# A change to a kernel

A Trainium2 kernel in raw Bass. Each change is traced through the code before it is run; then its result is given, and at the end why.

## The inputs

The reference program's inputs, by name, type and shape:

~~~text
L0_attn_a_X: float32 [4, 512, 128]
L0_attn_a_W_Q: float32 [128, 128]
L0_attn_a_W_K: float32 [128, 128]
L0_attn_a_W_V: float32 [128, 128]
L0_attn_b_time_maa_x: float32 [128]
L0_attn_b_time_maa: float32 [4, 1, 1, 128]
L0_attn_b_maa_w1: float32 [128, 128]
L0_attn_b_maa_w2: float32 [4, 32, 128]
L0_attn_b_decay_w1: float32 [64, 128]
L0_attn_b_decay_w2: float32 [64, 128]
L0_attn_b_aaa_w1: float32 [16, 128]
L0_attn_b_aaa_w2: float32 [16, 128]
L0_attn_b_kkk_w1: float32 [16, 128]
L0_attn_b_kkk_w2: float32 [16, 128]
L0_attn_b_gate_w1: float32 [128, 128]
L0_attn_b_gate_w2: float32 [128, 128]
L0_attn_b_ma_w1: float32 [16, 128]
L0_attn_b_ma_w2: float32 [16, 128]
L0_attn_b_mk_w1: float32 [16, 128]
L0_attn_b_mk_w2: float32 [16, 128]
L0_attn_b_time_decay: float32 [128]
L0_attn_b_time_faaaa: float32 [128]
L0_attn_b_time_aaaaa: float32 [128]
L0_attn_b_time_misc_a: float32 [128]
L0_attn_b_time_misc_k: float32 [128]
L0_attn_b_Wr: float32 [128, 128]
L0_attn_b_Wk: float32 [128, 128]
L0_attn_b_Wv: float32 [128, 128]
L0_attn_b_Wo: float32 [128, 128]
L0_attn_b_ln_w: float32 [128]
L0_attn_b_ln_b: float32 [128]
L0_ffn_Wqkv: float32 [6, 128, 3072]
L0_ffn_q_scale: float32 [6, 64]
L0_ffn_k_scale: float32 [6, 64]
L0_ffn_Wo: float32 [6, 1024, 128]
L0_ffn_ln_g: float32 [6, 128]
L0_ffn_ln_b: float32 [6, 128]
L0_ffn_W1: float32 [6, 128, 682]
L0_ffn_b1: float32 [6, 682]
L0_ffn_W2: float32 [6, 341, 128]
L0_ffn_b2: float32 [6, 128]
~~~

## The kernel

This version passes the check below. Parts that the changes do not touch are left out, as marked.

~~~python
from collections import namedtuple
from contextlib import ExitStack
import numpy as np
import concourse.bass as bass
from concourse import mybir
F32 = mybir.dt.float32
I32 = mybir.dt.int32
ALU = mybir.AluOpType
ACT = mybir.ActivationFunctionType
AX = mybir.AxisListType
P = 128
DIM = 128
BATCH, SEQ = 4, 512
EPS = 1e-5
LOWEST = -3.0e38
DEPTH, HEADS, HD, WINDOW = 6, 16, 64, 32
INNER = HEADS * HD
PAIRS = HEADS // 2
HID = DIM * 4 * 2 // 3
TILES = DEPTH * BATCH * SEQ // P
N_CONSTS = 9
# ... lines 22 to 24 left out
def retention(nc, shared, ins, x_dram, tables, scales):
    x, ident = shared["x"], shared["ident"]
    with ExitStack() as ctx:
        def sb(name, shape):
            return ctx.enter_context(nc.sbuf_tensor("ret_" + name, shape, F32))
        def sem(name):
            return ctx.enter_context(nc.semaphore("ret_" + name))
# ... lines 32 to 36 left out
        mhalf = sb("mhalf", [P, 4])
        stats = sb("stats", [P, 16, 6])
        meanvar = sb("meanvar", [P, 16, 2])
        rstd = sb("rstd", [P, 16])
# ... lines 41 to 44 left out
        k_t = sb("k_t", [P, 2, SEQ])
# ... lines 46 to 55 left out
        consts_set, stats_set, var_set, rstd_set = sem("consts_set"), sem("stats_set"), sem("var_set"), sem("rstd_set")
# ... lines 57 to 61 left out
        pe_pt, pt_set, pe_o, x_set = sem("pe_pt"), sem("pt_set"), sem("pe_o"), sem("x_set")
        block = ctx.enter_context(nc.Block())
# ... lines 64 to 66 left out
        def _(sp):
            load_x(sp, 0)
            sp.dma_start(ident[:, :], tables["ident"]).then_inc(w_in, 16)
            sp.dma_start(w[:, :, :], ins["table_ret_w"]).then_inc(w_in, 16)
            sp.dma_start(xpos[:, :, :], ins["table_xpos"]).then_inc(xpos_in, 16)
            for b in range(1, BATCH):
                load_x(sp, b)
            sp.dma_start(decay[:, :], ins["table_decay"]).then_inc(decay_in, 16)
            sp.dma_start(base[:, :, :, :], tables["rot"]).then_inc(rest_in, 16)
            for n in range(2):
                sp.dma_start(qk_scale[:, n, :, :], scales[n].partition_broadcast(P)).then_inc(rest_in, 16)
            sp.dma_start(shared["mask"][:, :], tables["mask"]).then_inc(rest_in, 16)
            sp.wait_ge(rest_in, 64)
        @block.tensor
        def _(pe):
            def turn_in(b):
                pe.wait_ge(xn_set, b + 1)
                if b:
                    pe.wait_ge(rotated, 4 * b - 1)
                for T in range(4):
                    last = pe.transpose(banks[0][:, T * P:(T + 1) * P], x_n[:, b % 2, T, :], ident[:, :])
                last.then_inc(pe_x, 1)
# ... lines 89 to 121 left out
            def weigh(n):
                pe.wait_ge(pt_set, n + 1)
                pe.wait_ge(v_set, n // 4 + 1)
                if n:
                    pe.wait_ge(x_set, n)
# ... lines 127 to 155 left out
        def _(act):
            def keep_x(b):
                act.wait_ge(pe_x, b + 1)
                if b > 1:
                    act.wait_ge(pe_v, b - 1)
                act.copy(x_t[:, b % 2, :], banks[0][:, :]).then_inc(xt_set, 1)
            def keep_v(b):
                act.wait_ge(pe_v, b + 1)
                if b > 1:
                    act.wait_ge(pe_o, 4 * (b - 1))
                act.copy(v[:, b % 2, :, :], banks[2][:, :].rearrange("p (t d) -> p t d", t=4)).then_inc(v_set, 1)
            act.preload_act_table_set(TABLE)
            keep_x(0)
            keep_v(0)
            for n in range(RET_TILES + 1):
                b, i = n // 4 + 1, n % 4
                if n:
                    act.wait_ge(pe_pt, n)
                    if n > 2:
                        act.wait_ge(pe_o, n - 2)
                    act.copy(p_t[:, (n - 1) % 2, :], banks[5 + (n - 1) % 2][:, :]).then_inc(pt_set, 1)
                if n < RET_TILES:
                    act.wait_ge(max_set, n + 1)
                    if n >= 2:
                        act.wait_ge(prob_set, n - 1)
                    act.activation(e[:, n % 2, :], banks[3 + n % 2][:, :], ACT.Exp, bias=neg_max[:, n:n + 1],
                                   accum_out=row_sum[:, n:n + 1]).then_inc(e_set, 1)
                if b < BATCH and i == 0:
                    keep_x(b)
                if b < BATCH and i == 3:
                    keep_v(b)
        @block.vector
        def _(dve):
            def statistics(b):
                dve.wait_ge(x_in[b], 16)
                for T in range(4):
                    n = 4 * b + T
                    dve.bn_stats(stats[:, n, :], x[:, n, :]).then_inc(stats_set, 1)
                    dve.wait_ge(stats_set, 2 * n + 1)
                    dve.bn_aggr(meanvar[:, n, :], stats[:, n, :]).then_inc(stats_set, 1)
            def normed(b):
                dve.wait_ge(rstd_set, b + 1)
                if b > 1:
                    dve.wait_ge(pe_x, b - 1)
                for T in range(4):
                    n = 4 * b + T
                    last = dve.tensor_scalar(x_n[:, b % 2, T, :], x[:, n, :], meanvar[:, n, 0:1], rstd[:, n:n + 1],
                                             ALU.subtract, ALU.mult)
                last.then_inc(xn_set, 1)
# ... lines 205 to 220 left out
            def output(n):
                dve.wait_ge(pe_o, n + 1)
                dve.tensor_tensor(x[:, n, :], banks[7][:, 0:DIM], x[:, n, :], ALU.add).then_inc(x_set, 1)
            dve.memset(mhalf[:, :], -0.5).then_inc(consts_set, 1)
# ... lines 225 to 262 left out
        def _(pool):
            def inverse_std(b):
                rows = slice(4 * b, 4 * b + 4)
                pool.wait_ge(consts_set, 1)
                pool.wait_ge(stats_set, 8 * b + 8)
                pool.tensor_scalar(rstd[:, rows], meanvar[:, rows, 1], EPS, 1.0, ALU.add, ALU.mult).then_inc(var_set, 1)
                pool.wait_ge(var_set, b + 1)
                pool.tensor_tensor(rstd[:, rows], rstd[:, rows], mhalf[:, :], ALU.pow).then_inc(rstd_set, 1)
            def join(b, i, to):
                pool.wait_ge(rotated, 4 * b + i + 2)
                if b > 1:
                    pool.wait_ge(pe_s, 4 * (b - 1))
                pool.tensor_tensor(to[:, b % 2, :], turned[:, i, :], turned[:, i + 1, :], ALU.add).then_inc(joined, 1)
            inverse_std(0)
            join(0, 0, q_t)
            join(0, 2, k_t)
            for b in range(1, BATCH):
                inverse_std(b)
            for b in range(1, BATCH):
                join(b, 0, q_t)
                join(b, 2, k_t)
CHUNKS = ("k0", "q0", "k1", "q1")
PARTS = {"k0": 0, "q0": 1, "k1": 2, "q1": 3, "v0": 4, "v1": 5}
GROUPS = TILES // 4
NAMES = (
    "staged", "proj_v0", "proj_v1", "v_out0", "v_out1", "scored", "masked0", "masked1", "off0", "off1",
    "exped0", "exped1", "summed_p0", "summed_p1", "inv0", "inv1", "prob0", "prob1", "pe_pt0", "pe_pt1", "pt_set0", "pt_set1", "weighed0", "weighed1",
# ... lines 290 to 292 left out
    "hid0", "hid1", "hid2", "pe_down", "x_set",
) + tuple(f"{kind}_{c}" for kind in ("proj", "rotated", "squared", "summed", "roped", "united", "turned", "kept")
# ... lines 295 to 300 stand in the diff
    with ExitStack() as ctx:
        def sb(name, shape):
            return ctx.enter_context(nc.sbuf_tensor(shared["tag"] + name, shape, F32))
        def ps(name):
            return ctx.enter_context(nc.psum_tensor(shared["tag"] + name, [P, 512], F32))
# ... lines 306 to 309 left out
        vec = sb("vec", [P, 2, 9])
        center_m = sb("center_m", [P, P])
        mean_m = sb("mean_m", [P, P])
        eps = sb("eps", [P, 1])
        shift_back = sb("shift_back", [P, 1])
        mhalf = sb("mhalf", [P, 16])
        stats = sb("stats", [P, 16, 6])
        meanvar = sb("meanvar", [P, 16, 2])
        rstd = sb("rstd", [P, 16])
        xst = sb("xst", [P, BATCH, SEQ + 4])
# ... lines 320 to 329 left out
        k_t = sb("k_t", [P, PAIRS, WINDOW + SEQ])
        v_nat = sb("v_nat", [P, 2, 2, 8, HD])
        v_w = sb("v_w", [P, 2, 4, 8, HD])
        s_m = sb("s_m", [P, 2, 2, 8, 2 * WINDOW])
# ... lines 334 to 343 left out
        work = [ps(f"work{n}") for n in range(4)]
        bank_s = [ps("bank_s0"), ps("bank_s1")]
        bank_o = ctx.enter_context(nc.psum_tensor(shared["tag"] + "bank_o", [P, 2, 512], F32))
        done, passed = shared["done"], shared["passed"]
        loads = shared["loads"]
        qkv_in, wo_in, mlp_in = loads["qkv"], loads["wo"], loads["mlp"]
        v_in = [loads["v0"], loads["v1"]]
        run = shared["run"]
        tile0, group0, layer0 = run * TILES, run * GROUPS, run * DEPTH
# ... lines 353 to 359 stand in the diff
            "t_q0": (3, 3, 1, 1),
            "t_k0": (0, 0, 2, 2),
# ... lines 362 to 366 left out
            "wo": (1, 3, 3, 2),
# ... lines 368 to 380 left out
        FIRST_IN, LAST_IN, LAST_UNIT, FIRST_PV, LAST_PV = "k0", "v1", "k1", 0, 1
        def wait(eng, name, tile):
            if isinstance(tile, int) and not 0 <= tile < TILES:
                return
            eng.wait_ge(done[name], tile + (tile0 + 1))
        def wait_group(eng, name, group):
            group = group.number if isinstance(group, Group) else group
            if isinstance(group, int) and not 0 <= group < GROUPS:
                return
            eng.wait_ge(done[name], group + (group0 + 1))
        def wait_x(eng, group):
            if isinstance(group, int) and not -BATCH <= group < GROUPS:
                return
            eng.wait_ge(done["x_set"], group + (x0 + 1))
# ... lines 395 to 399 left out
        def live_group(group):
            group = group.number if isinstance(group, Group) else group
            return not isinstance(group, int) or 0 <= group < GROUPS
# ... lines 403 to 415 left out
        block = ctx.enter_context(nc.Block())
        @block.sync
        def _(sp):
# ... lines 419 to 422 left out
            def load_wo(layer):
                sp.dma_start(w_o[:, layer % 2, :, :], w["wo"][layer]).then_inc(wo_in, 16)
            def load_mlp(layer):
# ... lines 426 to 428 left out
                sp.dma_start(vec[:, half, :], w["vec"][layer]).then_inc(mlp_in, 16)
# ... lines 430 to 446 left out
            def layer_loads(layer, first, last):
                for n in range(16):
                    spread_values(layer, n)
                    if not last:
# ... lines 451 to 457 left out
                        if n == 11:
                            sp.wait_ge(mlp_in, 48 * layer + 48 * (layer0 + 1))
                            apart(sp, layer)
                            if not first:
                                sp.wait_ge(done["x_set"], 4 * layer + x0)
                                apart(sp, layer)
                            load_mlp(layer + 1)
                        if n == 0:
                            sp.wait_ge(qkv_in, 256 * layer + 256 * (layer0 + 1))
                            apart(sp, layer)
                            if not first:
# ... lines 469 to 477 left out
            sp.wait_ge(consts_set, N_CONSTS * (run + 1))
# ... lines 479 to 481 left out
            layer_loads(DEPTH - 1, False, True)
            sp.wait_ge(wo_in, 16 * (layer0 + DEPTH))
# ... lines 484 to 489 stand in the diff
                if not live(t):
                    return
# ... lines 492 to 496 left out
                pe.matmul(bank[:, :], xs[:, T, :], w_qkv[:, g.half, col:col + 512], start=True, stop=True
                          ).then_inc(done["proj_" + c], 1)
            def turn(t, T, g, c, bank):
# ... lines 500 to 502 left out
                for n in range(4):
                    last = pe.transpose(bank[:, P * n:P * (n + 1)], roped[:, CHUNKS.index(c), T % 2, P * n:P * (n + 1)],
                                        ident[:, :])
                last.then_inc(done["turned_" + c], 1)
            def scores(t, T, g, part):
# ... lines 508 to 512 left out
                for hp in range(4 * part, 4 * part + 4):
                    for j in range(2):
                        rows = slice(64 * j, 64 * j + 64)
                        for n in range(4):
                            key = P * T + WINDOW * n
                            last = pe.matmul(bank_s[j][WINDOW * n:WINDOW * (n + 1), 64 * hp:64 * hp + 64],
# ... lines 519 to 529 left out
            def weigh(t, T, g, j):
# ... lines 531 to 533 left out
                if j == FIRST_PV:
                    pe.wait_ge(v_in[T % 2], (2 * g.number + (tile0 // 2 + T // 2 + 1)) * 160)
# ... lines 536 to 546 left out
            def project_out(t, T, g, bank):
# ... lines 548 to 553 left out
                for n in range(PAIRS):
                    last = pe.matmul(bank[:, 0:P], w_o[:, g.half, n, :], o_t[:, T % 2, n, :], start=n == 0, stop=n == PAIRS - 1)
                last.then_inc(done["pe_wo"], 1)
            def center(g, bank):
                if not live_group(g):
                    return
                wait(pe, "mid_set", 4 * g.number + 3)
                pe.matmul(bank[:, :], center_m[:, :], mshift[:, g.pair, 0:SEQ], start=True, stop=True
                          ).then_inc(done["pe_center"], 1)
            def variance(g, bank):
                if not live_group(g):
                    return
                wait_group(pe, "center_sq", g)
                pe.matmul(bank[:, :], mean_m[:, :], c_sq[:, :], start=True, stop=True).then_inc(done["pe_var"], 1)
            def up(g, kind, k, bank):
                if not live_group(g):
# ... lines 570 to 572 left out
                pe.matmul(bank[0:n, :], w_1[:, g.half, 3 * (kind == "lin") + k, 0:n], x_c[:, :], start=True, stop=True
                          ).then_inc(done[f"pe_{kind}{k}"], 1)
            def down(g, bank):
                if not live_group(g):
                    return
                for k in range(3):
                    wait_group(pe, f"hid{k}", g)
# ... lines 580 to 587 stand in the diff
                    wait(pe, "squared_k1", N - 3)
                    project(*at(5), "v1", work[(1 + row) % 4])
                    wait(pe, "ot_set0", N - 7)
                    weigh(*at(7), 1)
                    wait_group(pe, "gelu0", G - 3)
# ... lines 593 to 622 left out
                elif T == 1:
                    wait(pe, "squared_k1", N - 3)
                    project(*at(3), "q1", work[(3 + row) % 4])
                    wait_group(pe, "gelu2", G - 3)
                    up(of(3), "gate", 1, work[(0 + row) % 4])
                    wait(pe, "v_out0", N - 5)
                    project(*at(5), "v1", work[(1 + row) % 4])
                    wait(pe, "ot_set0", N - 7)
                    weigh(*at(7), 1)
                    wait_group(pe, "hid0", G - 3)
# ... lines 633 to 635 left out
                    wait_group(pe, "gelu1", G - 3)
# ... lines 637 to 654 left out
                    project(*at(2), "k1", work[(3 + row) % 4])
                    wait(pe, "pt_set0", N - 6)
                    project(*at(4), "v0", work[(0 + row) % 4])
# ... lines 658 to 663 stand in the diff
                    wait(pe, "squared_k1", N - 3)
                    project(*at(5), "v1", work[(3 + row) % 4])
                    wait(pe, "ot_set0", N - 7)
# ... lines 667 to 669 left out
                    wait_group(pe, "hid2", G - 3)
                    turn(*at(4), "k0", work[(1 + row) % 4])
                    wait(pe, "squared_q1", N - 3)
# ... lines 673 to 678 stand in the diff
                    project(*at(2), "k0", work[(1 + row) % 4])
                    wait(pe, "pt_set1", N - 6)
                    project(*at(2), "q0", work[(2 + row) % 4])
                    wait(pe, "masked1", N - 5)
                    scores(*at(4), 0)
                    wait_group(pe, "hid1", G - 3)
# ... lines 685 to 696 left out
                    project(*at(4), "v0", work[(0 + row) % 4])
                    scores(*at(4), 1)
                elif T == 3:
# ... lines 700 to 703 left out
                    wait_group(pe, "center_set", G - 2)
                    project(*at(5), "v1", work[(3 + row) % 4])
# ... lines 706 to 711 left out
                    wait_group(pe, "std_read", G - 2)
# ... lines 713 to 718 left out
                    project(*at(2), "k0", work[(1 + row) % 4])
                    wait(pe, "pt_set1", N - 6)
                    project(*at(2), "q0", work[(2 + row) % 4])
                    wait(pe, "masked1", N - 5)
                    scores(*at(4), 0)
                    wait_x(pe, G - 3)
                    turn_probs(*at(6), 0, work[(3 + row) % 4])
                    wait(pe, "kept_q1", N - 4)
                    project_out(*at(7), work[(0 + row) % 4])
                    wait(pe, "ot_set1", N - 7)
                    weigh(*at(6), 0)
# ... lines 730 to 733 left out
                    wait(pe, "pt_set0", N - 6)
                    up(of(2), "gate", 0, work[(3 + row) % 4])
# ... lines 736 to 756 stand in the diff
                if not live(t):
                    return
# ... lines 759 to 764 left out
            def guess(t, T, g):
# ... lines 766 to 769 left out
                act.activation(y_n[:, :], ssq[:, T % 2, :, :].rearrange("p c h -> p (c h)"), ACT.Ln,
                               scale=float(2 ** RSQRT_SHIFT)).then_inc(done["log_set"], 1)
                wait(act, "log_set", t)
                act.activation(y_n[:, :], y_n[:, :], ACT.Exp, bias=shift_back[:, :], scale=-0.5
                               ).then_inc(done["guessed"], 1)
            def keep(t, T, g, c):
# ... lines 776 to 780 left out
                if c[0] == "k":
                    wait(act, "scored", t - 3)
                    out = k_t[:, hp:hp + 4, WINDOW + P * T:WINDOW + P * (T + 1)]
# ... lines 784 to 786 left out
                act.copy(out, src).then_inc(done["kept_" + c], 1)
            def values_out(t, T, g, gp):
# ... lines 789 to 791 left out
                if live(t - 1):
                    act.wait_ge(v_in[(T - 1) % 2], (2 * g.number + (tile0 // 2 + (T - 1) // 2 + 1)) * 160)
# ... lines 794 to 822 left out
            def center_out(g):
                if not live_group(g):
                    return
                wait_group(act, "pe_center", g)
                for k in range(3):
                    wait_group(act, f"pe_gate{k}", g.number - 1)
                    wait_group(act, f"pe_lin{k}", g.number - 1)
                act.copy(x_c[:, :], work[(BANK["ct"] + g.row) % 4][:, :]).then_inc(done["center_set"], 1)
            def inv_std(g):
                if not live_group(g):
                    return
                wait_group(act, "pe_var", g)
                wait_group(act, "xn_set", g.number - 1)
                act.activation(std[:, :], work[(BANK["va"] + g.row) % 4][:, :], ACT.Ln, bias=eps[:, :]).then_inc(done["std_read"], 1)
                wait_group(act, "std_read", g)
                act.activation(std[:, :], std[:, :], ACT.Exp, scale=-0.5).then_inc(done["std_set"], 1)
            def gain_bias(g):
                if not live_group(g):
# ... lines 841 to 843 left out
                act.activation(x_c[:, :], x_c[:, :], ACT.Identity, bias=vec[:, g.half, 1:2], scale=vec[:, g.half, 0:1]
                               ).then_inc(done["xg_set"], 1)
            def gelu(g, k):
                if not live_group(g):
                    return
                n = min(P, HID - P * k)
                wait_group(act, f"pe_gate{k}", g)
# ... lines 851 to 857 stand in the diff
                    inv_std(of(2))
                if T == 1:
# ... lines 860 to 862 left out
                keep(*at(4), "q0")
                keep(*at(4), "k0")
# ... lines 865 to 870 stand in the diff
                    act.preload_act_table_set(TABLE)
                if T == 1 and live_group(G - 3):
                    act.preload_act_table_set(TABLE)
# ... lines 874 to 884 left out
                if T == 0:
                    gelu(of(3), 2)
# ... lines 887 to 899 stand in the diff
            def rotate(t, T, g, c):
                if not live(t):
# ... lines 902 to 916 left out
            def sum_squares(t, T, g, c):
# ... lines 918 to 921 left out
                dve.tensor_reduce(ssq[:, T % 2, i, :], sq[:, i % 2, :].rearrange("p (h d) -> p h d", h=8),
                                  AX.X, ALU.add).then_inc(done["summed_" + c], 1)
            def norms(t, T, g, step):
# ... lines 925 to 940 left out
                else:
                    wait(dve, "norm2", t)
                    wait(dve, "united_" + LAST_UNIT, t - 2)
                    dve.scalar_tensor_tensor(rnorm[:, T % 2, :, :].rearrange("p c h -> p (c h)"), u, 1.5, y,
                                             ALU.add, ALU.mult).then_inc(done["unit_set"], 1)
            def mask_max(t, T, g, j):
# ... lines 947 to 951 left out
                first = 0 if T > 0 else 2 * WINDOW
# ... lines 953 to 970 left out
            def mid(t, T, g):
# ... lines 972 to 974 left out
                if T == 0:
                    wait_x(dve, g.number - 2)
                bank = work[(BANK["wo"][T] + g.row) % 4]
                for rows, first in ((slice(0, 64), P * T), (slice(64, P), P * T + 1)):
                    last = dve.tensor_tensor(mshift[rows, g.pair, first:first + P], bank[rows, 0:P],
                                             xst[rows, g.row, first:first + P], ALU.add)
                last.then_inc(done["mid_set"], 1)
            def mid_norm(g):
                if not live_group(g):
# ... lines 984 to 987 left out
            def hidden(g, k):
                if not live_group(g):
# ... lines 990 to 994 left out
                dve.scalar_tensor_tensor(h, work[(BANK[f"wa{k}"] + g.row) % 4][0:n, :], vec[0:n, g.half, 5 + k:6 + k], h, ALU.add, ALU.mult
                                         ).then_inc(done[f"hid{k}"], 1)
            def finish(g):
                if not live_group(g):
                    return
# ... lines 1000 to 1009 stand in the diff
                    finish(of(3))
                sum_squares(*at(2), "k1")
# ... lines 1012 to 1029 left out
                if T == 3:
                    hidden(of(2), 0)
                rotate(*at(1), "q1")
# ... lines 1033 to 1068 stand in the diff
                if not live(t):
                    return
                wait_x(pool, g.number - BATCH)
                wait(pool, "proj_" + LAST_IN, t - 4)
                apart(pool, t)
                pool.tensor_copy(xs[:, T, :], xst[:, g.row, P * T:P * (T + 1)]).then_inc(done["staged"], 1)
            def rope(t, T, g, c):
# ... lines 1076 to 1080 left out
                pool.tensor_tensor(roped[:, i, T % 2, :], rot_c[:, i % 2, :], rot_s[:, i % 2, :], ALU.add
# ... lines 1082 to 1091 left out
            def off_max(t, T, g, j):
# ... lines 1093 to 1095 left out
                s = s_m[:, T % 2, j, :, :]
                pool.tensor_tensor(s, s, smax[:, T % 2, j, :].unsqueeze(2).broadcast_to([P, 8, 2 * WINDOW]), ALU.subtract
                                   ).then_inc(done[f"off{j}"], 1)
            def scale_probs(t, T, g, j):
                if not live(t):
                    return
                wait(pool, f"inv{j}", t)
# ... lines 1103 to 1110 stand in the diff
                unit(*at(2), "k0")
                scale_probs(*at(4), 1)
                unit(*at(2), "q1")
                scale_probs(*at(4), 0)
                rope(*at(1), "k1")
                rope(*at(1), "q1")
# ... lines 1117 to 1127 stand in the diff
HS = 8
EPS_HEAD = 0.00064
PIECE = 64
PIECES = SEQ // PIECE
SCAN_COLS = BATCH * PIECES
ROOT_E = float(np.exp(-0.5))
def counted(ctx, nc, prefix, order):
    where = {}
    for engine, names in order.items():
        semaphore = ctx.enter_context(nc.semaphore(f"{prefix}_{engine}_steps"))
        for n, name in enumerate(names):
            assert name not in where
            where[name] = (semaphore, n + 1)
    def done(instruction, *name):
        instruction.then_inc(where[name][0], 1)
    def need(engine, *names):
        for name in names:
            semaphore, count = where[name]
            engine.wait_ge(semaphore, count)
    return done, need
def mixer(nc, shared, ins):
    with ExitStack() as ctx:
        def sb(name, shape):
            return ctx.enter_context(nc.sbuf_tensor("mix_" + name, shape, F32))
# ... lines 1152 to 1162 left out
        vec = {n: vecs[:, i:i + 1] for i, n in enumerate(VECS)}
# ... lines 1164 to 1197 left out
def mixer_inputs(nc, shared, ins, mats, vecs, mat, vec, kept):
    x, ident = shared["x"], shared["ident"]
    with ExitStack() as ctx:
        def sb(name, shape):
            return ctx.enter_context(nc.sbuf_tensor("mixin_" + name, shape, F32))
        mhalf = sb("mhalf", [P, 4])
        stats = sb("stats", [P, 16, 6])
        meanvar = sb("meanvar", [P, 16, 2])
        rstd = sb("rstd", [P, 16])
# ... lines 1207 to 1230 left out
        loaded = ctx.enter_context(nc.semaphore("mixin_loaded"))
        spread_in = ctx.enter_context(nc.semaphore("mixin_spread_in"))
        done, need = counted(ctx, nc, "mixin", IN_ORDER)
        block = ctx.enter_context(nc.Block())
        @block.sync
        def _(sp):
            sp.dma_start(vecs[:, :], ins["table_vec"]).then_inc(loaded, 16)
            sp.dma_start(mats[:, :, :], ins["table_mix"]).then_inc(loaded, 16)
            sp.dma_start(kept["spread"][:, :, :], ins["table_spread"]).then_inc(spread_in, 16)
            sp.wait_ge(spread_in, 16)
        @block.tensor
        def _(pe):
# ... lines 1243 to 1253 left out
            def log(b, *freed):
                need(pe, ("lo_t", b))
                for g in range(4):
                    rows = slice(32 * g, 32 * g + 32)
                    need(pe, freed[g])
                    product(g % 2, "maa2", lo_t[rows, b, :], rows, "pe_log", b, g)
            def first(b):
# ... lines 1261 to 1329 left out
        def _(act):
# ... lines 1331 to 1400 left out
        def _(dve):
            def statistics(b):
                for T in range(4):
                    n = 4 * b + T
                    done(dve.bn_stats(stats[:, n, :], x[:, n, :]), "st", b, "part", T)
                    need(dve, ("st", b, "part", T))
                    done(dve.bn_aggr(meanvar[:, n, :], stats[:, n, :]), "st", b, "whole", T)
            def normed(b):
                need(dve, ("rstd", b))
                for T in range(4):
                    n = 4 * b + T
                    last = dve.tensor_scalar(x_n[:, b, T * P:(T + 1) * P], x[:, n, :], meanvar[:, n, 0:1],
                                             rstd[:, n:n + 1], ALU.subtract, ALU.mult)
                done(last, "x_n", b)
# ... lines 1415 to 1430 left out
            def first(b):
# ... lines 1432 to 1532 left out
        def _(pool):
            for b in ALL_B:
                rows = slice(4 * b, 4 * b + 4)
                need(pool, ("consts",), ("st", b, "whole", 3))
                done(pool.tensor_scalar(rstd[:, rows], meanvar[:, rows, 1], EPS, 1.0, ALU.add, ALU.mult), "var", b)
                need(pool, ("var", b))
                done(pool.tensor_tensor(rstd[:, rows], rstd[:, rows], mhalf[:, :], ALU.pow), "rstd", b)
            def whole_xm(b):
                for g in range(4):
                    need(pool, ("xm_part", b, g))
                    done(pool.tensor_tensor(xm_of(b, g), xm_of(b, g), xc[:, b, 1:SEQ + 1], ALU.add), "xm", b, g)
            def k_factor(b):
                need(pool, ("ma", b))
                if b:
                    need(pool, ("k_factor", b - 1))
                done(pool.tensor_tensor(a_ma[:, :], a[:, b, :], ma[:, b, :], ALU.mult), "a_ma", b)
                need(pool, ("a_ma", b))
                done(pool.tensor_tensor(ma[:, b, :], a[:, b, :], ma[:, b, :], ALU.add), "a_plus_ma", b)
                need(pool, ("a_plus_ma", b))
                done(pool.tensor_tensor(ma[:, b, :], ma[:, b, :], a_ma[:, :], ALU.subtract), "k_factor", b)
            whole_xm(0)
            whole_xm(1)
            whole_xm(2)
            k_factor(0)
            whole_xm(3)
            k_factor(1)
            k_factor(2)
            k_factor(3)
SCAN_STEPS = 8
# ... lines 1562 to 1565 left out
READ_STEPS = SCAN_STEPS // 2
# ... lines 1567 to 1603 left out
def mixer_scan(nc, shared, ins, mat, vec, kept):
    with ExitStack() as ctx:
        def sb(name, shape):
            return ctx.enter_context(nc.sbuf_tensor("scan_" + name, shape, F32))
        x, ident, spread = shared["x"], shared["ident"], kept["spread"]
# ... lines 1609 to 1618 left out
        entry = sb("entry", [P, BATCH, PIECES, HS])
# ... lines 1620 to 1622 left out
        eps = sb("eps", [P, 1])
        banks = [ctx.enter_context(nc.psum_tensor(f"scan_bank{n}", [P, 512], F32)) for n in range(8)]
        done, need = counted(ctx, nc, "scan", scan_order())
# ... lines 1626 to 1662 left out
        gather_in = ctx.enter_context(nc.semaphore("scan_gather_in"))
        gather = spread
        block = ctx.enter_context(nc.Block())
        @block.sync
        def _(sp):
            need(sp, ("fill", SCAN_BLOCKS, "last"), ("pe_last_w",))
            sp.dma_start(gather[:, :, :], ins["table_gather"]).then_inc(gather_in, 16)
        @block.tensor
        def _(pe):
            def fill(p, f):
# ... lines 1673 to 1676 left out
                bank = fill_bank(p, f)
                if f == "last":
                    to = bank[:, 0:SCAN_COLS * HS].rearrange("p (c j) -> p c j", j=HS)
                    for j in range(HS):
                        last = pe.matmul(to[:, :, j], spread[:, j, :], r_last, start=True, stop=True)
                else:
                    source = by_time[f[:-1]][:, :, p * SCAN_STEPS:(p + 1) * SCAN_STEPS]
                    to = in_pairs(bank).rearrange("p s c j -> p c s j")
# ... lines 1685 to 1687 left out
            def read(p, half):
# ... lines 1689 to 1693 left out
                first = 1 + p % 2 * SCAN_STEPS + half * READ_STEPS
# ... lines 1695 to 1766 left out
        def _(act):
            def widen(p, f):
# ... lines 1769 to 1776 left out
                to = b_wide[:, slots_of(p), :, items] if f[:-1] == "b" else kr_wide[
# ... lines 1778 to 1814 left out
        def _(dve):
# ... lines 1816 to 1875 left out
            def enter(c):
                need(dve, ("carry", c - 1), ("entry", 1))
                done(dve.tensor_tensor(entry[:, :, c, :], carried(c - 1), local[:, :, c - 1, :], ALU.add), "entry", c)
# ... lines 1879 to 1900 left out
            done(dve.tensor_reduce(yz_at[:, PIECE - 1, :, :], seen[:, 1, :, :, :], AX.X, ALU.add), "y_last")
            widen_m(1)
            widen_m(2)
            for c in range(1, PIECES):
                if c > 1:
                    enter(c)
# ... lines 1907 to 1909 left out
            def output(b):
                need(dve, ("pe_out", b))
                rows = x[:, 4 * b:4 * b + 4, :]
                done(dve.tensor_tensor(rows, banks[b][:, :].rearrange("p (t d) -> p t d", t=4), rows, ALU.add), "out", b)
            for b in ALL_B:
                need(dve, ("guess_sq", b))
                done(dve.scalar_tensor_tensor(guess_sq[:, b, :], banks[4 + b][:, :], EPS_HEAD, guess_sq[:, b, :],
                                              ALU.add, ALU.mult), "half_step", b)
                need(dve, ("half_step", b))
                done(dve.scalar_tensor_tensor(guess[:, b, :], guess_sq[:, b, :], -3.0, guess[:, b, :],
                                              ALU.add, ALU.mult), "scale", b)
                need(dve, ("scale", b))
                done(dve.scalar_tensor_tensor(gated[:, b, :], guess[:, b, :], kept["ln_w_half"][:, :],
                                              banks[b][:, :], ALU.mult, ALU.mult), "normed", b)
                need(dve, ("normed", b))
                done(dve.scalar_tensor_tensor(gated[:, b, :], gated[:, b, :], vec["ln_b"], bonus[:, b, :],
                                              ALU.add, ALU.add), "summed", b)
                need(dve, ("summed", b))
                done(dve.tensor_tensor(gated[:, b, :], gated[:, b, :], kept["g"][:, b, :], ALU.mult), "gated", b)
# ... lines 1929 to 1944 stand in the diff
            return ctx.enter_context(nc.sbuf_tensor(name, shape, F32))
        shared = {
            "x": sb("x_outer", [P, 16, DIM]),
            "ident": sb("ident", [P, P]),
            "mask": sb("band", [P, 4 * WINDOW]),
# ... lines 1950 to 1958 stand in the diff
        for phase in phases:
            if phase == "retention":
                retention(nc, shared, ins, ins["L0_attn_a_X"], tables, (ins["L0_ffn_q_scale"], ins["L0_ffn_k_scale"]))
# ... lines 1962 to 1969 stand in the diff
    q = np.arange(P)[:, None] % WINDOW
    c = np.arange(2 * WINDOW)[None, :]
    seen = (c >= q) & (c <= q + WINDOW)
    seen = np.concatenate([seen, seen & ((np.arange(P)[:, None] >= WINDOW) | (c >= WINDOW))], 1)
    t["mask"] = np.where(seen, f(0), f(-1e30)).astype(f)
    pos = np.arange(SEQ, dtype=f)
    half = np.arange(0, HD, 2, dtype=f)
    freq = (f(1.0) / np.power(f(10000.0), half / f(HD))).astype(f)
    angle = (pos[:, None] * freq[None, :]).astype(f)
    scale = np.power(((half + f(0.4 * HD)) / f(1.4 * HD)).astype(f)[None, :],
                     ((pos - f(SEQ // 2)) / f(WINDOW // 2)).astype(f)[:, None]).astype(f)
# ... lines 1981 to 1985 left out
    half = DIM // 2
# ... lines 1987 to 2007 left out
def stack_layout(ins):
    f = np.float32
    qkv = ins.pop("L0_ffn_Wqkv").reshape(DEPTH, DIM, 3, HEADS, HD)
# ... lines 2011 to 2013 left out
    wo = ins.pop("L0_ffn_Wo").reshape(DEPTH, 2, 2, 2, 2, HD, DIM)
# ... lines 2015 to 2018 left out
    vec = np.zeros((DEPTH, P, 9), f)
    vec[:, :, 0], vec[:, :, 1] = ins.pop("L0_ffn_ln_g"), ins.pop("L0_ffn_ln_b")
    vec[:, :, 8] = ins.pop("L0_ffn_b2")
    for k in range(3):
        n = min(P, HID - P * k)
        for kind, first in enumerate((HID, 0)):
            rows = slice(first + P * k, first + P * k + n)
# ... lines 2026 to 2069 left out
def kernel(**inputs):
# ... lines 2071 to 2074 left out
    ins = {k: nc.dram_tensor(k, v.shape, mybir.dt.from_np(v.dtype), kind="ExternalInput").ap()
# ... lines 2076 to 2079 left out
~~~

## The check

Each version is built for the chip and then run in the instruction-level simulator with its race detector on. The run must end, and the outputs must be finite and agree with the reference within bounds. A version can fail by a data race, a semaphore race, a deadlock, NaN or inf, wrong values, a read of memory that it has not written, or a refusal by the build. The simulator fills memory that was never written with NaN and refuses most reads of bytes that still belong to an earlier tile.

## Change 1, to the kernel above

~~~diff
--- before.py
+++ after.py
@@ -295,6 +295,7 @@
           for c in CHUNKS) + ("norm0", "norm1", "norm2", "log_set", "guessed")
 RSQRT_SHIFT = 16
 TABLE = "natural_log_exp_and_others"
+GELU_TABLE = "gelu_and_others"
 Group = namedtuple("Group", ("number", "layer", "row", "pair", "half"))
 def ffn_stack(nc, shared, w):
     xo, ident, rot, mask = shared["x"], shared["ident"], shared["rot"], shared["mask"]
@@ -353,7 +354,13 @@
         x0 = run * (GROUPS + BATCH) + BATCH
         entry = shared["entry"]
         consts_set, x_var, x_stats, x_rstd = (entry[n] for n in ("consts_set", "x_var", "x_stats", "x_rstd"))
-        xn_nat, x_turned, x_back, pe_back = (entry[n] for n in ("xn_nat", "x_turned", "x_back", "pe_back"))
+        xn_nat, x_turned, x_back, pe_back, x_added = (entry[n] for n in (
+            "xn_nat", "x_turned", "x_back", "pe_back", "x_added"))
+        early = [bank_s[0][:, :], bank_s[1][:, :], bank_o[:, 0, :], bank_o[:, 1, :]]
+        def natural(s):
+            return s_m[:, s // 2, s % 2, :, :].rearrange("p a b -> p (a b)")
+        def is_slot(n, which):
+            return isinstance(n, int) and n == which
         BANK = {
             "p_q1": (1, 1, 0, 3),
             "p_v1": (2, 0, 0, 3),
@@ -484,6 +491,12 @@
             sp.wait_ge(mlp_in, 48 * (layer0 + DEPTH))
             sp.wait_ge(v_in[0], 160 * (tile0 + TILES) // 2)
             sp.wait_ge(v_in[1], 160 * (tile0 + TILES) // 2)
+            for s in range(BATCH if shared["out"] is not None else 0):
+                sp.wait_ge(x_added, BATCH * run + s + 1)
+                sp.dma_start(shared["out"][s].rearrange("(t p) d -> p t d", p=P), xo[:, 4 * s:4 * s + 4, :]
+                             ).then_inc(loads["stored"], 16)
+            if shared["out"] is not None:
+                sp.wait_ge(loads["stored"], 16 * BATCH)
         @block.tensor
         def _(pe):
             def project(t, T, g, c, bank):
@@ -580,8 +593,28 @@
                     n = min(P, HID - P * k)
                     last = pe.matmul(bank[:, :], w_2[0:n, g.half, k, :], hid[0:n, k, :], start=k == 0, stop=k == 2)
                 last.then_inc(done["pe_down"], 1)
+            def turn_in(s):
+                pe.wait_ge(xn_nat, 16 * run + 4 * s + 4)
+                for n in range(4):
+                    last = pe.transpose(early[s][:, P * n:P * (n + 1)],
+                                        natural(s)[:, P * n:P * (n + 1)], ident[:, :])
+                last.then_inc(x_turned, 1)
+            def turn_back(s):
+                if s == BATCH - 1:
+                    wait_x(pe, GROUPS - 1)
+                else:
+                    pe.wait_ge(x_back, (BATCH - 1) * run + s + 1)
+                for n in range(4):
+                    last = pe.transpose(early[s][:, P * n:P * (n + 1)],
+                                        natural(s)[:, P * n:P * (n + 1)], ident[:, :])
+                last.then_inc(pe_back, 1)
             def slot(N, T, G, at, of):
                 row = of(0).row
+                if is_slot(N, 4):
+                    pe.wait_ge(consts_set, N_CONSTS * (run + 1))
+                    for s in range(1, BATCH):
+                        turn_in(s)
+                    wait_x(pe, -1)
                 if T == 0:
                     wait(pe, "kept_k1", N - 5)
                     project(*at(3), "q1", work[(0 + row) % 4])
@@ -658,6 +691,8 @@
                     scores(*at(4), 1)
                     wait(pe, "mid_set", N - 7)
                     up(of(3), "lin", 2, work[(1 + row) % 4])
+                    if is_slot(N, TILES + 9):
+                        turn_back(0)
                 elif T == 2:
                     wait(pe, "kept_k1", N - 5)
                     project(*at(3), "q1", work[(2 + row) % 4])
@@ -673,6 +708,9 @@
                     turn_probs(*at(6), 1, work[(2 + row) % 4])
                     wait(pe, "v_out1", N - 5)
                     up(of(3), "lin", 1, work[(3 + row) % 4])
+                    if is_slot(N, TILES + 10):
+                        turn_back(1)
+                        turn_back(2)
                     wait(pe, "kept_q0", N - 4)
                     turn(*at(4), "q1", work[(0 + row) % 4])
                     wait(pe, "kept_k0", N - 4)
@@ -736,21 +774,9 @@
                     wait(pe, "mid_set", N - 7)
                     project(*at(4), "v0", work[(0 + row) % 4])
                     scores(*at(4), 1)
-            pe.wait_ge(consts_set, N_CONSTS * (run + 1))
-            for s in range(BATCH):
-                pe.wait_ge(xn_nat, 16 * run + 4 * s + 4)
-                for n in range(4):
-                    last = pe.transpose(work[s][:, P * n:P * (n + 1)],
-                                        s_m[:, s // 2, s % 2, 2 * n:2 * n + 2, :], ident[:, :])
-                last.then_inc(x_turned, 1)
-            wait_x(pe, -1)
+            turn_in(0)
             slots(pe, slot)
-            for s in range(BATCH):
-                pe.wait_ge(x_back, BATCH * run + s + 1)
-                for n in range(4):
-                    last = pe.transpose(work[s][:, P * n:P * (n + 1)],
-                                        s_m[:, s // 2, s % 2, 2 * n:2 * n + 2, :], ident[:, :])
-                last.then_inc(pe_back, 1)
+            turn_back(BATCH - 1)
         @block.scalar
         def _(act):
             def square(t, T, g, c):
@@ -851,7 +877,16 @@
                 wait_group(act, "pe_down", g.number - 1)
                 act.activation(hid[0:n, k, :], work[(BANK[f"wg{k}"] + g.row) % 4][0:n, :], ACT.Gelu, bias=vec[0:n, g.half, 2 + k:3 + k]
                                ).then_inc(done[f"gelu{k}"], 1)
+            def enter(s):
+                act.wait_ge(x_turned, BATCH * run + s + 1)
+                act.copy(xst[0:64, s, 0:SEQ], early[s][0:64, :])
+                act.copy(xst[64:P, s, 1:SEQ + 1], early[s][64:P, :]).then_inc(done["x_set"], 1)
             def slot(N, T, G, at, of):
+                if is_slot(N, 3):
+                    act.wait_ge(consts_set, N_CONSTS * (run + 1))
+                if is_slot(N, 4):
+                    for s in range(1, BATCH):
+                        enter(s)
                 if T == 3:
                     center_out(of(2))
                 if T == 3:
@@ -865,6 +900,8 @@
                 heads_out(*at(7), 1)
                 if T == 3:
                     gain_bias(of(2))
+                if is_slot(N, TILES + 7):
+                    act.preload_act_table_set(GELU_TABLE)
                 probs_out(*at(6), 1)
                 keep(*at(4), "q1")
                 if T == 0 and live_group(G - 2):
@@ -887,13 +924,8 @@
                 values_out(*at(4), 0)
                 if T == 3:
                     gelu(of(2), 0)
-            act.wait_ge(consts_set, N_CONSTS * (run + 1))
             act.preload_act_table_set(TABLE)
-            for s in range(BATCH):
-                act.wait_ge(x_turned, BATCH * run + s + 1)
-                bank = work[s]
-                act.copy(xst[0:64, s, 0:SEQ], bank[0:64, :])
-                act.copy(xst[64:P, s, 1:SEQ + 1], bank[64:P, :]).then_inc(done["x_set"], 1)
+            enter(0)
             slots(act, slot)
         @block.vector
         def _(dve):
@@ -1000,10 +1032,44 @@
                 wait_group(dve, "pe_down", g)
                 bank = work[(BANK["w2"] + g.row) % 4]
                 for rows, first in ((slice(0, 64), 0), (slice(64, P), 1)):
-                    last = dve.scalar_tensor_tensor(xst[rows, g.row, first:first + SEQ], bank[rows, :], vec[rows, g.half, 8:9],
+                    to = xst[rows, g.row, first:first + SEQ]
+                    if isinstance(g.number, int) and g.number == GROUPS - 1:
+                        to = natural(BATCH - 1)[rows, :]
+                    last = dve.scalar_tensor_tensor(to, bank[rows, :], vec[rows, g.half, 8:9],
                                                     mshift[rows, g.pair, first:first + SEQ], ALU.add, ALU.add)
                 last.then_inc(done["x_set"], 1)
+            def statistics(first, last):
+                for n in range(first, last):
+                    dve.bn_stats(stats[:, n, :], xo[:, n, :]).then_inc(x_stats, 1)
+                dve.wait_ge(x_stats, 32 * run + first + last)
+                for n in range(first, last):
+                    dve.bn_aggr(meanvar[:, n, :], stats[:, n, :]).then_inc(x_stats, 1)
+            def normed(first, last):
+                dve.wait_ge(x_rstd, 2 * run + (1 if first == 0 else 2))
+                for n in range(first, last):
+                    dve.tensor_scalar(natural(n // 4)[:, P * (n % 4):P * (n % 4 + 1)], xo[:, n, :], meanvar[:, n, 0:1],
+                                      rstd[:, n:n + 1], ALU.subtract, ALU.mult).then_inc(xn_nat, 1)
+            def turn_round(s):
+                back = natural(s)
+                dve.tensor_copy(back[0:64], xst[0:64, s, 0:SEQ])
+                dve.tensor_copy(back[64:P], xst[64:P, s, 1:SEQ + 1]).then_inc(x_back, 1)
+            def add_to_outer(s):
+                dve.wait_ge(pe_back, BATCH * run + s + 1)
+                rows = xo[:, 4 * s:4 * s + 4, :]
+                dve.tensor_tensor(rows, early[s][:, :].rearrange("p (t d) -> p t d", t=4), rows, ALU.add
+                                  ).then_inc(x_added, 1)
             def slot(N, T, G, at, of):
+                if is_slot(N, 2):
+                    normed(4, 16)
+                if is_slot(N, TILES + 7):
+                    wait_x(dve, GROUPS - 2)
+                    wait(dve, "pe_pt0", TILES - 1)
+                    wait(dve, "pe_pt1", TILES - 1)
+                    for s in range(BATCH - 1):
+                        turn_round(s)
+                if is_slot(N, TILES + 10):
+                    for s in range(BATCH - 1):
+                        add_to_outer(s)
                 if T == 2:
                     mid_norm(of(2))
                 if T == 2:
@@ -1033,36 +1099,14 @@
                 invert(*at(4), 0)
                 mask_max(*at(3), 0)
                 mask_max(*at(3), 1)
-            dve.memset(mhalf[:, :], -0.5).then_inc(consts_set, 1)
-            dve.memset(eps[:, :], EPS).then_inc(consts_set, 1)
-            dve.memset(shift_back[:, :], float(0.5 * np.log(2.0 ** RSQRT_SHIFT))).then_inc(consts_set, 1)
-            dve.memset(mean_m[:, :], 1.0 / P).then_inc(consts_set, 1)
-            dve.tensor_scalar(center_m[:, :], ident[:, :], 1.0 / P, None, ALU.subtract).then_inc(consts_set, 1)
-            for n in range(16):
-                dve.bn_stats(stats[:, n, :], xo[:, n, :]).then_inc(x_stats, 1)
-            dve.wait_ge(x_stats, 32 * run + 16)
-            for n in range(16):
-                dve.bn_aggr(meanvar[:, n, :], stats[:, n, :]).then_inc(x_stats, 1)
             dve.memset(xst[64:P, :, 0:1], 0.0).then_inc(consts_set, 1)
+            statistics(0, 4)
+            normed(0, 4)
+            statistics(4, 16)
             dve.memset(mshift[64:P, :, 0:1], 0.0).then_inc(consts_set, 1)
-            dve.memset(k_t[:, :, 0:WINDOW], 0.0).then_inc(consts_set, 1)
             dve.memset(v_nat[96:P, 1, :, :, :], 0.0).then_inc(consts_set, 1)
-            dve.wait_ge(x_rstd, run + 1)
-            for n in range(16):
-                dve.tensor_scalar(s_m[:, n // 8, n // 4 % 2, 2 * (n % 4):2 * (n % 4) + 2, :].rearrange("p a b -> p (a b)"),
-                                  xo[:, n, :], meanvar[:, n, 0:1], rstd[:, n:n + 1], ALU.subtract, ALU.mult
-                                  ).then_inc(xn_nat, 1)
-            wait_x(dve, -1)
             slots(dve, slot)
-            wait_x(dve, GROUPS - 1)
-            for s in range(BATCH):
-                back = s_m[:, s // 2, s % 2, :, :].rearrange("p a b -> p (a b)")
-                dve.tensor_copy(back[0:64], xst[0:64, s, 0:SEQ])
-                dve.tensor_copy(back[64:P], xst[64:P, s, 1:SEQ + 1]).then_inc(x_back, 1)
-            for s in range(BATCH):
-                dve.wait_ge(pe_back, BATCH * run + s + 1)
-                rows = xo[:, 4 * s:4 * s + 4, :]
-                dve.tensor_tensor(rows, work[s][:, :].rearrange("p (t d) -> p t d", t=4), rows, ALU.add)
+            add_to_outer(BATCH - 1)
         @block.gpsimd
         def _(pool):
             def stage(t, T, g):
@@ -1103,8 +1147,16 @@
                 s = s_m[:, T % 2, j, :, :]
                 pool.tensor_tensor(s, s, inv[:, j, :].unsqueeze(2).broadcast_to([P, 8, 2 * WINDOW]), ALU.mult
                                    ).then_inc(done[f"prob{j}"], 1)
+            def inverse_std(n, first, last):
+                pool.wait_ge(x_stats, 32 * run + 2 * last)
+                cols = slice(first, last)
+                pool.tensor_scalar(rstd[:, cols], meanvar[:, cols, 1], EPS, 1.0, ALU.add, ALU.mult).then_inc(x_var, 1)
+                pool.wait_ge(x_var, 2 * run + n)
+                pool.tensor_tensor(rstd[:, cols], rstd[:, cols], mhalf[:, cols], ALU.pow).then_inc(x_rstd, 1)
             def slot(N, T, G, at, of):
                 stage(*at(0))
+                if is_slot(N, 0):
+                    inverse_std(2, 4, 16)
                 rope(*at(1), "k0")
                 rope(*at(1), "q0")
                 unit(*at(2), "q0")
@@ -1117,11 +1169,15 @@
                 off_max(*at(3), 0)
                 unit(*at(2), "k1")
                 off_max(*at(3), 1)
-            pool.wait_ge(consts_set, N_CONSTS * run + 1)
-            pool.wait_ge(x_stats, 32 * run + 32)
-            pool.tensor_scalar(rstd[:, :], meanvar[:, :, 1], EPS, 1.0, ALU.add, ALU.mult).then_inc(x_var, 1)
-            pool.wait_ge(x_var, run + 1)
-            pool.tensor_tensor(rstd[:, :], rstd[:, :], mhalf[:, :], ALU.pow).then_inc(x_rstd, 1)
+            pool.memset(mhalf[:, :], -0.5).then_inc(consts_set, 1)
+            pool.memset(eps[:, :], EPS).then_inc(consts_set, 1)
+            pool.memset(shift_back[:, :], float(0.5 * np.log(2.0 ** RSQRT_SHIFT))).then_inc(consts_set, 1)
+            pool.wait_ge(consts_set, N_CONSTS * run + 4)
+            inverse_std(1, 0, 4)
+            pool.memset(mean_m[:, :], 1.0 / P).then_inc(consts_set, 1)
+            pool.tensor_scalar(center_m[:, :], ident[:, :], 1.0 / P, None, ALU.subtract).then_inc(consts_set, 1)
+            pool.memset(k_t[:, :, 0:WINDOW], 0.0).then_inc(consts_set, 1)
+            pool.wait_ge(consts_set, N_CONSTS * (run + 1))
             slots(pool, slot)
 MATS = ("maa1", "maa2", "r", "k", "v", "o", "gate1", "gate2", "wa1", "wa2", "k1", "k2", "ones", "mean")
 VECS = ("maa_x", "maa0", "maa1", "maa2", "maa3", "decay", "faaaa", "aaaaa", "misc_a", "misc_k", "ln_w", "ln_b")
@@ -1929,16 +1985,6 @@
                 if b:
                     output(b - 1)
             output(BATCH - 1)
-def store(nc, shared, out):
-    with ExitStack() as ctx:
-        stored = ctx.enter_context(nc.semaphore("stored"))
-        block = ctx.enter_context(nc.Block())
-        @block.sync
-        def _(sp):
-            for b in range(BATCH):
-                sp.dma_start(out[b].rearrange("(t p) d -> p t d", p=P), shared["x"][:, 4 * b:4 * b + 4, :]
-                             ).then_inc(stored, 16)
-            sp.wait_ge(stored, 16 * BATCH)
 def program(nc, ins, out, phases=("retention", "stack0", "mixer", "stack1")):
     with ExitStack() as ctx:
         def sb(name, shape):
@@ -1950,9 +1996,9 @@
             "rot": sb("rot_tables", [P, DEPTH, 4, 4, HD]),
         }
         shared["done"] = {n: ctx.enter_context(nc.semaphore("ffn_" + n)) for n in NAMES}
-        shared["loads"] = {n: ctx.enter_context(nc.semaphore("ffn_in_" + n)) for n in ("qkv", "wo", "mlp", "v0", "v1")}
+        shared["loads"] = {n: ctx.enter_context(nc.semaphore("ffn_in_" + n)) for n in ("qkv", "wo", "mlp", "v0", "v1", "stored")}
         shared["entry"] = {n: ctx.enter_context(nc.semaphore("ffn_" + n)) for n in (
-            "consts_set", "x_var", "x_stats", "x_rstd", "xn_nat", "x_turned", "x_back", "pe_back")}
+            "consts_set", "x_var", "x_stats", "x_rstd", "xn_nat", "x_turned", "x_back", "pe_back", "x_added")}
         shared["passed"] = ctx.enter_context(nc.semaphore("ffn_passed"))
         tables = {k: ins["table_" + k] for k in ("ident", "mask", "rot")}
         stack_weights = {k: ins["table_ffn_" + k] for k in ("qkv", "wo", "w1", "w2", "vec")}
@@ -1962,8 +2008,8 @@
             elif phase == "mixer":
                 mixer(nc, shared, ins)
             else:
-                ffn_stack(nc, {**shared, "tag": phase + "_", "run": int(phase == "stack1")}, stack_weights)
-        store(nc, shared, out)
+                run = int(phase == "stack1")
+                ffn_stack(nc, {**shared, "tag": phase + "_", "run": run, "out": out if run else None}, stack_weights)
 def shape_tables():
     f = np.float32
     t = {"ident": np.eye(P, dtype=f)}
~~~

### Trace

1. Inventory, in diff order.
- `GELU_TABLE` is a name. `x_added` is a new semaphore. `early` names bank_s0, bank_s1 and both banks of `bank_o`, and `natural(s)` is `s_m[:, s//2, s%2]`.
- SP stores `xo` by sequence after `x_added`, counting `loads["stored"]`.
- PE: `turn_in(0)` runs before the slots and `turn_in(1..3)` plus `wait_x(-1)` at slot 4. `turn_back` runs at 105, at 106 and after the slots.
- ACT: `enter(0)` runs before the slots, the consts wait is at slot 3, and `enter(1..3)` is at slot 4. A Gelu preload sits at 103.
- DVE: statistics and `normed` are split. `normed(4,16)` is at slot 2, `turn_round` at 103 and `add_to_outer` at 106 and at the end. The last `finish` writes `natural(3)`.
- Pool: `inverse_std` is split. Six constants move there.
- `store` goes. The dictionaries gain `stored` and `x_added`, and `out` is passed for run 1.

2. `consts_set`. DVE now gives xst, mshift and v_nat, which is 3. Pool gives mhalf, eps, shift_back, mean_m, center_m and k_t, which is 6. The sum is 9 = `N_CONSTS`. Pool waits for `9*run + 4`: its own three plus the xst memset. Could the mshift memset stand in for one of Pool's? DVE issues it only after `normed(0, 4)`, which waits for `x_rstd >= 2*run+1`, and that follows Pool's wait. Exactly four increments can exist there, so mhalf has been written before `pow` reads it.

3. Statistics counts, run 0. Four `bn_stats` give 4 and the wait is 0+4. Four `bn_aggr` give 8, and Pool waits 2*4 = 8. DVE then stops on `x_rstd`, so nothing else reaches 8. Twelve `bn_stats` give 20 and the wait is 4+16. Twelve more give 32, and Pool waits 2*16. `x_var` and `x_rstd` are each 1 then 2, and run 1 asks 3 and 4. `xn_nat` is 4, then 16, against 4, 8, 12, 16. Each dependent Pool pair has its wait.

4. Do ACT and PE read constants before their late waits? ACT may use `shift_back` in a slot before 3. Pool runs `wait_ge(consts_set, 9*(run+1))` before its slots, so every `staged` increment follows all nine. Projections depend on staged tiles, and the norms depend on projections. A guess is therefore behind the memsets even without ACT's own wait. Pool's operands (memset, and `ident` minus a constant) are all in SBUF, so no PSUM rule is touched.

5. Startup chain. DVE `normed(0,4)` feeds PE `turn_in(0)` (xn_nat 4), which writes bank_s0. ACT `enter(0)` then makes x_set 1. Pool `stage` of group 0 asks `wait_x(-4)`, which is -4+4+1 = 1. Tile 4 asks 2, which is `enter(1)`. Column 0 of xst was memset apart from the entered columns, and Pool's wait for 9 covers it.

6. Slot 4 as a possible cycle. PE waits for ACT's `enter(3)`, so ACT must finish slots 0 to 3. Which work of those slots needs PE slot 4? `keep`, `values_out` and the heads work on tile N-4 or older, dead at N=3. A guess for tile 0 needs DVE sums. DVE's `sum_squares(*at(2), "k1")` of tile 0 is early in DVE slot 2, ahead of `rotate(*at(1), "q1")` of tile 1, the work that PE slot 4 feeds (`project(*at(3), "q1")`). DVE slot 2 starts with `normed(4,16)`, which needs Pool slot 0, and that needs x_stats 32, issued before DVE's slots, and, for `stage`, x_set 1 from `enter(0)`. The positions of the other sums and of the guess are left out. The printed lines show no cycle.

7. Slot 4 memory. `natural(0)` and `natural(1)` are overwritten by tile 0's `mask_max`, which needs `scores` of tile 0, in PE slot 4 after all turns in. bank_s0 and bank_s1 are rewritten by scores after `wait_x(pe, -1)`, that is x_set 4, so ACT has read all four early banks. `bank_o` is first rewritten by `weigh`, later still. Work banks are no longer touched on entry, so the slots before 4 need no guard for them. `mid` reads xst behind the output projection, also past PE slot 4.

8. The removed `wait_x(dve, -1)`: who relied on it? `mid` at T=0 of group 0 waits `wait_x(-2)` and reads row 0 after `pe_wo`. The Act increments to x_set are all ordered before the first `finish`, so no count can be met by the wrong engine.

9. The end on DVE. TILES is 96 and GROUPS is 24. The hunk's last context line is `if T == 2:` and the following line is `finish(of(3))`. So group 22 finishes at slot 4*25+2 = 102, and the wait for `GROUPS - 2` at 103 looks back, not forward. If that were T=3 the wait would precede its own increment; it is not. `pe_pt0` and `pe_pt1` of tile 95 come at PE slot 101. They close the last reads of `s_m`, including `natural(3)`, which group 23 writes at slot 106.

10. `add_to_outer(0..2)` at DVE slot 106 wants pe_back 3 before `finish` of group 23 in that slot. PE gives these at 105 and in the middle of 106, after a wait on `hid2` of group 23 and `up lin 1`. Does `hid2` come from DVE slot 106 or later? Before `finish` in that slot only `add_to_outer(0..2)` and `mid_norm(of(2))` stand, and `down`, which `finish` needs, requires all three `hid`; so the hidden steps must sit at 105 or earlier. `x_back` 1 to 3 come from slot 103. No cycle follows.

11. PSUM at the end. turn_back(0) writes bank_s0 after `x_back`, which is behind DVE's last mask and behind pe_pt of tile 95. Banks 2 and 3 were last read by `heads_out` of tile 95, and PE has already projected that tile out at 102, after ot_set. turn_back(3) waits for `wait_x(GROUPS - 1)`, raised by the finish that wrote `natural(3)`, both row halves. Group 23 is row 3, so rows 0 to 2 of xst hold groups 20 to 22, which `turn_round` copies with the same shifted columns.

12. Counts across runs. x_back is 3 per run and asked as `3*run+s+1`; pe_back and x_added are 4 per run and asked as `4*run+s+1`. The store in run 1 asks 5 to 8, so it reads each sequence after its add, and the final wait is 64 = 16*4.

13. Tables. Behind the preload at ACT slot 103 at most copies and Gelu remain. The skill says that copy is in every set. The preload of `TABLE` at 105 is a cost question only; back-end loads cover any activation.

14. `is_slot` needs integer N at 0 to 4 and at 103 to 106; `slots` is left out. The names with guards imply unrolled ends.

15. Weighing. No fault was found. The riskiest new access is `turn_in(1..3)` from `s_m` into bank_s1 and `bank_o` at slot 4, closed by `wait_x(pe, -1)`. The remaining doubt is a cycle through hidden slot order. The forecast is a pass.

Verdict before the run: it passes the check (chance of passing: 80 in 100).

### Result

The version deadlocked.

~~~text
DeadlockException: Deadlock detected!
simulate(): machine quiescent with 7 timeline(s) still parked — deadlock:
  Core 0: DVE waits for PE, PE waits for ACT, ACT waits for DVE.
  The program has branches, so an instruction said to be still to come may never run.
  Core 0: DVE is stuck at I-19539 (EventSemaphore, just before kernel.py:944): ffn_proj_k1 (Sem153) is 1 and must be >= 2. PE I-1906 (Matmult, kernel.py:510) would add 1, but comes 1 instruction after I-1905, where PE is stuck; 126 more instructions would add to it.
  Core 0: PE is stuck at I-1905 (EventSemaphore, just before kernel.py:510): ffn_x_set (Sem150) is 1 and must be >= 2. ACT I-15531 (TensorCopy, kernel.py:883) would add 1, but comes 3 instructions after I-15527, where ACT is stuck; 38 more instructions would add to it.
  Core 0: ACT is stuck at I-15527 (EventSemaphore, just before kernel.py:789): ffn_rotated_k1 (Sem157) is 1 and must be >= 2. DVE I-19541 (TensorTensor, kernel.py:946) would add 1, but comes 2 instructions after I-19539, where DVE is stuck; 126 more instructions would add to it.
  Core 0: PL is stuck at I-24806 (TensorTensor, kernel.py:1125): ffn_rotated_k1 (Sem157) is 1 and must be >= 2. DVE I-19541 (TensorTensor, kernel.py:946) would add 1, but comes 2 instructions after I-19539, where DVE is stuck; 126 more instructions would add to it.
  ... the rest is left out
~~~

## Trying a fix

PE stops on `ffn_x_set` at 1, needing 2. Run 0 has `x0` = 4, so this is group -3: the printed `wait_x(pe, G - 3)` of the T == 3 branch at slot 3, where G is 0. `wait_x` lets groups from -4 count entries. The change's `is_slot(N, 4)` in ACT moved `enter(1)`, the second entry, behind ACT slot 3. ACT first needs `rotated_k1` 2 from DVE; DVE needs `proj_k1` 2; that matmul stands behind PE's wait. Pool is held by the same rotation; three parked timelines are cut from the message. A repair can let slot 3 pass without an entry while keeping the wait for real finishes. The entry no longer uses `work` banks, so group -3 guards nothing. Other printed `wait_x` calls fall later or need entry 0.

~~~diff
--- before.py
+++ after.py
@@ -760,5 +760,6 @@
                     wait(pe, "masked1", N - 5)
                     scores(*at(4), 0)
-                    wait_x(pe, G - 3)
+                    if live_group(G - 3):
+                        wait_x(pe, G - 3)
                     turn_probs(*at(6), 0, work[(3 + row) % 4])
                     wait(pe, "kept_q1", N - 4)
~~~

With `live_group(G - 3)`, PE at slot 3 projects k1 of tile 1, DVE rotates it, ACT squares it and reaches `enter(1)`, and PE turns in the other sequences at slot 4. Real finishes, group 0 onward, are still awaited, also where G is symbolic. No count changes. The waits dropped at slots 7 and 11 ask for entries that `wait_x(pe, -1)` already covers. The remaining risk is a hidden fault in the rearranged end, so a pass is likely. Chance of passing: 80 in 100.

The patched version passed the check.

The pass confirms that the patch breaks the cycle; the patched version was not run on a chip. It cures the fault: `live_group` drops the waits on entries and keeps those on each `finish`, and no overlap or part of the change is given up. That group -3 guards nothing rests partly on left-out lines, though the pass agrees. One guard drops the waits of slots 3, 7 and 11 together, so the run does not test the three apart.

## Why change 1 failed

The rule: a wait in an in-order stream may ask only for increments that can come without the work queued behind it. It comes from the code's arithmetic and the message. The passing kernel raised `x_set` to 4 before any slot of ACT, PE or DVE, so unfiltered negative groups were harmless. The same streams and semaphores would hang a chip (not run). The Trainium skill's page on debugging hangs lists unsatisfiable semaphore waits as a cause.

The trace in hindsight. Step 6 went wrong. It asked which work of slots 0 to 3 needs PE slot 4, and never whether PE can reach slot 4. It closed with "The printed lines show no cycle." Yet `wait_x(pe, G - 3)` is printed in the T == 3 branch, and `wait_x` is printed with its lower bound of `-BATCH`. Step 5 had already used the formula for -4; the same sum for -3 would have shown the fault.

Step 8 looked for those who relied on x_set around the removed `wait_x(dve, -1)` and named only `mid`. The moved `wait_x(pe, -1)` had also covered every later negative-group wait on PE, and no step visited those. Step 15 named a cycle as the remaining doubt but put it down to hidden slot order, while the deciding lines were in view. The counts in steps 2, 3, 9 and 12 hold when recounted.

To carry over. When increments that used to precede a pipelined loop move into one of its slots, evaluate every wait on that semaphore in the slots up to and including that one with real numbers, including unchanged waits whose index is negative there but not filtered out. For each, ask whether the increment it needs can come without the work queued behind the wait.
